# A change to a kernel

A Trainium2 kernel in raw Bass. Each change is traced through the code before it is run; then its result is given, and at the end why.

## The inputs

From the reference program:

~~~python
kernel_name = 'mk_gnn_preln_d4_gnn_r32_df30d0'
~~~

The reference program's inputs, by name, type and shape:

~~~text
x: float32 [3125, 64]
src: int32 [103125]
dst: int32 [103125]
edge_type_16: int32 [103125]
edge_weight: float32 [103125]
L0_gnn_W_key: float32 [64, 64]
L0_gnn_b_key: float32 [64]
L0_gnn_W_query: float32 [64, 64]
L0_gnn_b_query: float32 [64]
L0_gnn_W_value: float32 [64, 64]
L0_gnn_b_value: float32 [64]
L0_gnn_W_skip: float32 [64, 64]
L0_gnn_b_skip: float32 [64]
L1_gnn_W1_l: float32 [64, 128]
L1_gnn_b1: float32 [128]
L1_gnn_W1_r: float32 [64, 128]
L1_gnn_W2_l: float32 [128, 64]
L1_gnn_b2: float32 [64]
L1_gnn_W2_r: float32 [128, 64]
L2_gnn_weight: float32 [16, 64, 64]
~~~

## The kernel

This version passes the check below. Parts that the changes do not touch are left out, as marked.

~~~python
from contextlib import ExitStack
import concourse.bass as bass
from concourse import mybir
N = 3125
D = 64
HID = 128
E = 103125
R = 16
P = 128
BLOCKS = -(-N // P)
FULL_BLOCKS = N // P
TAIL = N - FULL_BLOCKS * P
NPAD = BLOCKS * P
GROUP = 8
SLOTS = 3
TILES = -(-E // (P * GROUP * SLOTS)) * GROUP * SLOTS
ITERS = TILES // (GROUP * SLOTS)
CHUNKS = -(-TILES // P)
COLS = CHUNKS * P
WINDOW = 2 * P
WINDOWS = (BLOCKS + 1) // 2
BANK = 512
ACC_BANKS = 4
CNT0 = 2 * WINDOWS * D
PER_BANK = BANK // P
TCHUNKS = -(-BLOCKS // PER_BANK)
EPS = 1e-5
PASSES = 7
FAR = 4096.0
STRIPE = 16
STRIPES = P // STRIPE
ALL_STRIPES = BLOCKS * STRIPES
CAP = 6
PAIRS = STRIPE * BLOCKS
RING = 5
ROUNDS = BLOCKS // RING
PACE = 2
LATE = ITERS // PACE
EARLY = BLOCKS - LATE
assert 0 < EARLY <= ITERS - BLOCKS and LATE * PACE == ITERS
def build(nc, x, src, dst, etype, weight, w_key, b_key, w_query, b_query, w_value, b_value,
# ... lines 42 to 46 left out
    ALU = mybir.AluOpType
    ACT = mybir.ActivationFunctionType
    AX = mybir.AxisListType
    ctx = ExitStack()
    with ctx:
        def sb(name, shape, dt=f32):
            return ctx.enter_context(nc.sbuf_tensor(name, shape, dt))
        def sem(name):
            return ctx.enter_context(nc.semaphore(name))
        def dram(name, shape, dt=f32):
            return nc.dram_tensor(name, shape, dt, kind="Internal").ap()
# ... lines 58 to 71 left out
        block_row = sb("block_row", [1, COLS], i32)
# ... lines 73 to 79 left out
        ones = sb("ones", [P, P])
# ... lines 81 to 88 left out
        X = sb("X", [P, BLOCKS, D])
        H = sb("H", [P, BLOCKS, D])
        dev = sb("dev", [P, BLOCKS, D])
        sq = sb("sq", [P, BLOCKS, D])
# ... lines 93 to 96 left out
        std = sb("std", [P, BLOCKS])
        rstd = sb("rstd", [P, BLOCKS])
        degree = sb("degree", [P, BLOCKS])
        rdeg = sb("rdeg", [P, BLOCKS])
        agg = sb("agg", [P, BLOCKS, D])
        light = sq
        planes = sb("planes", [P, BLOCKS, 3, D], bf16)
        hT = sb("hT", [D + 1, NPAD])
        ROWS = SLOTS * GROUP * D
        DESK = BLOCKS * 4 * D
        desk = sb("desk", [P, DESK + 4 * ROWS])
        proj = desk[:, 0:DESK].rearrange("p (b n) -> p b n", b=BLOCKS)
        own = proj[:, :, 0:2 * D]
        rel_out = desk[:, 0:4 * R * D].rearrange("p (k n) -> p k n", k=4)
        hot = desk[:, 0:SLOTS * GROUP * WINDOW].rearrange("p (s j w) -> p s j w", s=SLOTS, w=WINDOW)
        rows = desk[:, DESK:DESK + ROWS].rearrange("p (s j d) -> p s j d", s=SLOTS, d=D)
# ... lines 113 to 117 left out
        A = 8 * COLS
        BELOW = ALL_STRIPES + 1
        below = [desk[:, A + k * BELOW * CHUNKS:A + (k + 1) * BELOW * CHUNKS].rearrange("p (g j) -> p g j", j=CHUNKS) for k in range(2)]
        A += 2 * BELOW * CHUNKS
        ends_row = desk[0:1, A:A + 2 * COLS].rearrange("a (k t) -> a k t", k=2)
# ... lines 123 to 126 left out
        assert A + 2 * BELOW <= DESK + 4 * ROWS
        high_i, first_i = (desk[:, k * COLS:(k + 1) * COLS].bitcast(i32) for k in range(2))
        high_f, first_f, left_f, left2_f = (desk[:, k * COLS:(k + 1) * COLS] for k in range(2, 6))
        w_half = [desk[:, (6 * COLS + k * COLS // 2):(6 * COLS + (k + 1) * COLS // 2)].bitcast(bf16) for k in range(3)]
        check_row = desk[0:1, 8 * COLS:9 * COLS]
        check2_row = desk[0:1, 9 * COLS:10 * COLS]
        SPAN = WINDOWS * WINDOW
        A = 0
        BUILD = CAP * PAIRS + CAP * 4 * P + NPAD // 2 + 2 * NPAD
        arena = sb("arena", [P, BUILD])
        dst_col = arena[:, 0:COLS]
        to_col = arena[:, COLS:2 * COLS]
        w_col = arena[:, 2 * COLS:3 * COLS]
# ... lines 140 to 144 left out
        A = CAP * PAIRS
# ... lines 146 to 152 left out
        count_ring = arena[:, 0:RING * NPAD // 2].bitcast(bf16).rearrange("p (s b n) -> p s b n", s=RING, n=P)
# ... lines 154 to 163 left out
        row_i = agg[0:1, :, :].rearrange("a b d -> a (b d)")[:, 0:COLS].bitcast(i32)
        acc = ctx.enter_context(nc.psum_tensor("acc", [P, ACC_BANKS * BANK], f32))
        work = ctx.enter_context(nc.psum_tensor("work", [P, 4, BANK], f32))
        acc_blocks = acc[:, 0:BLOCKS * D].rearrange("p (b d) -> p b d", d=D)
        light_bank = [acc[:, k * BANK:(k + 1) * BANK] for k in range(ACC_BANKS)] + [work[:, k, :] for k in range(TCHUNKS - ACC_BANKS)]
        dense_bank = [work[:, k, :] for k in range(4)] + [acc[:, 0:BANK]]
# ... lines 170 to 172 left out
        fields_ready = sem("fields_ready")
        ends_ready = sem("ends_ready")
        edge_turned = sem("edge_turned")
        edge_copied = sem("edge_copied")
        below_ready, below_summed = sem("below_ready"), sem("below_summed")
        ends_stored, ends_loaded = sem("ends_stored"), sem("ends_loaded")
        setup_done = sem("setup_done")
        var_ready, std_ready = sem("var_ready"), sem("std_ready")
        node_ready = sem("node_ready")
        turned = sem("turned")
        turned_copied = sem("turned_copied")
        product = sem("product")
        product_copied = sem("product_copied")
# ... lines 186 to 189 left out
        acc_free = sem("acc_free")
# ... lines 191 to 200 left out
        weighted0, weighted = sem("weighted0"), sem("weighted")
        stripe_sum, stripe_taken = sem("stripe_sum"), sem("stripe_taken")
        count_full, count_stored = sem("count_full"), sem("count_stored")
        source_full = sem("source_full")
        light_turned, light_taken = sem("light_turned"), sem("light_taken")
        light_full, light_stored = sem("light_full"), sem("light_stored")
        planes_ready = sem("planes_ready")
        count_in = [sem(f"count_in{s}") for s in range(RING)]
        dense_sum, dense_taken = sem("dense_sum"), sem("dense_taken")
        light_in = [sem(f"light_in{s}") for s in range(RING)]
        light_used = [sem(f"light_used{s}") for s in range(RING)]
        staged = sem("staged")
        light_sum, light_copied = sem("light_sum"), sem("light_copied")
# ... lines 214 to 218 left out
        TURNS = ITERS + 1
        EDGE_FIELDS = 4
        FIELD_BANKS = -(-CHUNKS // PER_BANK)
        EDGE_BANKS = EDGE_FIELDS * FIELD_BANKS
        FULL_CHUNKS = E // (P * P)
        MORE = (E - FULL_CHUNKS * P * P) // P
        REST = E - FULL_CHUNKS * P * P - MORE * P
        GATE_BANKS = -(-BLOCKS // 2)
        SAGE1_BANKS = TCHUNKS
        SAGE2_BANKS = -(-BLOCKS // 4)
        REL_BANKS = 2 * BLOCKS
        SHARE = {1: [(0, 1, 2), (3, 4, 5), (6, 7)],
                 PACE: [(0, 1), (2, 3), (4,), (5, 6), (7,), ()]}
        NEAR = {0: 0, 3: 1}
        COUNTS, WEIGHTS = 0, 1
        def schedule(eng, p, iteration):
            if p == 0:
                with eng.Fori(0, BLOCKS) as i:
                    iteration(i, COUNTS, i, 0, 1)
                with eng.Fori(BLOCKS, BLOCKS + EARLY) as i:
                    iteration(i, WEIGHTS, i - BLOCKS, 0, 1)
                if BLOCKS + EARLY < ITERS:
                    with eng.Fori(BLOCKS + EARLY, ITERS) as i:
                        iteration(i, None, None, 0, 1)
            else:
                with eng.Fori(0, LATE) as r:
                    for u in range(PACE):
                        iteration(r * PACE + u, WEIGHTS, r + EARLY, u, PACE)
        block = ctx.enter_context(nc.Block())
        @block.sync
        def _(sp):
# ... lines 250 to 260 left out
            sp.wait_ge(ends_stored, 16)
            sp.dma_start(ends_row.rearrange("a k t -> a (k t)"), ends_d.rearrange("(a k) j q -> a (k j q)", a=1)).then_inc(ends_loaded, 16)
            def by_block(tab):
                return tab.rearrange("(b p) d -> p b d", p=P)
# ... lines 265 to 270 left out
                def store_lights(begin, end):
                    with sp.Fori(begin, end) as b:
                        sp.wait_ge(light_full, b + 1)
                        sp.sem_inc(store_turn, 1)
                        sp.dma_start(light_d[bass.ds(b, 1), :, :].rearrange("a p n -> (a p) n"), light_strip).then_inc(light_stored, 16)
# ... lines 276 to 323 left out
        def _(pool):
# ... lines 325 to 340 left out
            def gather(to, tab, idx, done):
                pool.indirect_dma_start(to, None, tab, bass.IndirectOffsetOnAxis(ap=idx, axis=0)).then_inc(done, 16)
            def near(p):
                q = NEAR[p]
                with pool.Fori(0, ITERS) as i:
                    for s in range(SLOTS):
                        pool.wait_ge(idx_ready[s], i + (q * TURNS + 1))
                        pool.wait_ge(slot_open[s], i + (q * TURNS + 1))
                        pool.sem_inc(slot_taken, 1)
                        for j in range(GROUP):
                            if p == 0:
                                gather(qv_rows[:, s, j, :], qv_tab, idx_slot[:, s, j:j + 1], gathered[s])
                                gather(key_rows[:, s, j, :], key_tab, key_slot[:, s, j:j + 1], gathered[s])
                            else:
                                gather(rows[:, s, j, :], rel_tab, idx_slot[:, s, j:j + 1], gathered[s])
            def everywhere(p):
                tab = (qv_tab, node_tab[1], node_tab[2], rel_tab, node_tab[4], node_tab[5], node_tab[6])[p]
                if p not in (0, 3):
                    pool.wait_ge(node_tab_stored, 16 * (1, 2, 3, 4, 5)[p - 1 if p < 3 else p - 2])
                with pool.Fori(0, TILES) as t:
                    pool.wait_ge(all_idx, t + (p * TILES + 1))
                    pool.sem_inc(slot_taken, 1)
                    gather((qv_rows if p == 0 else rows)[:, 0, 0, :], tab, idx_slot[:, 0, 0:1], all_rows[p])
                    if p == 0:
                        gather(key_rows[:, 0, 0, :], key_tab, key_slot[:, 0, 0:1], all_rows[p])
# ... lines 366 to 379 left out
        def _(vec):
            n = 0
            def done(last):
                nonlocal n
                last.then_inc(vec_step, 1)
                n += 1
                vec.wait_ge(vec_step, n)
            vec.memset(hT[D:D + 1, :], 1.0).then_inc(row_const, 1)
            vec.memset(b2_sb[:, :], 0.0).then_inc(row_const, 1)
            vec.wait_ge(edges_in, 12 * 16)
            vec.tensor_copy(src_f, src_raw)
            vec.tensor_copy(rel_f, et_raw)
            done(vec.tensor_copy(dst_f, dst_raw))
            vec.scalar_tensor_tensor(rel_f, src_f, float(R), rel_f, ALU.mult, ALU.add).then_inc(fields_ready, 1)
            vec.tensor_reduce(tile_min[:, :], dst_f, AX.X, ALU.min)
            done(vec.scalar_tensor_tensor(real_f, dst_f, float(NPAD), dst_f, ALU.is_lt, ALU.mult))
            done(vec.tensor_reduce(row_max[:, :], real_f, AX.X, ALU.max))
            vec.tensor_tensor(tile_max[:, :], row_max[:, :], tile_min[:, :], ALU.max).then_inc(ends_ready, 1)
            vec.wait_ge(ends_ready, 1)
            vec.wait_ge(pool_const, 14)
            for k, end in enumerate((tile_max, tile_min)):
                vec.tensor_tensor(below[k], end[:, :].unsqueeze(1).to_broadcast([P, BELOW, CHUNKS]),
                                  stripe0[:, :].unsqueeze(2).to_broadcast([P, BELOW, CHUNKS]), ALU.is_lt).then_inc(vec_step, 1)
                n += 1
            vec.wait_ge(vec_step, n)
            for k in range(2):
                vec.tensor_reduce(n_below[:, k, :], below[k], AX.X, ALU.add).then_inc(below_ready, 1)
            m = 0
            for field in (dst_col, to_col, rel_col[:, :], w_col):
                for c in range(FIELD_BANKS):
                    vec.wait_ge(edge_turned, m + 1)
                    size = min(PER_BANK, CHUNKS - PER_BANK * c) * P
                    vec.tensor_copy(field[:, c * BANK:c * BANK + size], work[:, m % 3, 0:size]).then_inc(edge_copied, 1)
                    m += 1
            vec.wait_ge(edge_turned, m + 1)
            vec.tensor_copy(ends_t, work[0:CHUNKS, m % 3, 0:2 * P].rearrange("p (k q) -> p k q", k=2)).then_inc(edge_copied, 1)
            m += 1
            vec.wait_ge(edge_copied, m)
# ... lines 418 to 425 left out
                done(vec.tensor_copy(w_half[k], left))
                done(vec.tensor_copy(w_plane[k][:, :], w_half[k]))
                if k < 2:
                    rest = (left_f, left2_f)[k]
                    done(vec.tensor_tensor(rest, left, w_plane[k][:, :], ALU.subtract))
                    left = rest
            for c in range(2):
                vec.wait_ge(edge_turned, m + 1)
                vec.tensor_scalar(first_i[:, c * COLS // 2:(c + 1) * COLS // 2], work[:, m % 3, 0:COLS // 2],
                                  float(N - 1), None, ALU.min).then_inc(edge_copied, 1)
                m += 1
            vec.wait_ge(edge_copied, m)
            done(vec.tensor_scalar(high_i, first_i, 7, None, ALU.arith_shift_right))
            done(vec.tensor_copy(first_f, high_i))
            vec.scalar_tensor_tensor(dst_loc[:, :], first_f, -float(P), dst_col, ALU.mult, ALU.add)
            vec.wait_ge(ends_loaded, 16)
            done(vec.tensor_scalar(row_i[:, :], ends_row[:, 0, :], float(N - 1), None, ALU.min))
            done(vec.tensor_scalar(block_row[:, :], row_i[:, :], 7, None, ALU.arith_shift_right))
            vec.tensor_tensor(check_row[:, 0:COLS - 1], ends_row[:, 1, 0:COLS - 1], ends_row[:, 0, 1:COLS], ALU.subtract)
            done(vec.tensor_tensor(check2_row, ends_row[:, 1, :], ends_row[:, 0, :], ALU.subtract))
            done(vec.tensor_reduce(found[:, 0:1], check_row[:, 0:COLS - 1], AX.X, ALU.max))
            done(vec.tensor_scalar(check_row, check2_row, -float(P), None, ALU.add))
            done(vec.tensor_reduce(found[:, 1:2], check_row, AX.X, ALU.max))
            vec.tensor_scalar(check_row, ends_row[:, 0, :], float(NPAD), None, ALU.is_lt)
            done(vec.tensor_scalar(check2_row, check2_row, 1.0, None, ALU.is_lt))
            done(vec.tensor_tensor(check_row, check_row, check2_row, ALU.mult))
            done(vec.tensor_reduce(found[:, 2:3], check_row, AX.X, ALU.max))
            vec.wait_ge(below_summed, 1)
            sums = work[0:1, 3, 0:2 * BELOW].rearrange("a (k g) -> a k g", k=2)
            done(vec.tensor_copy(n_below[0:1, :, :], sums))
            vec.tensor_copy(first_tile[:, :], n_below[0:1, 0, 0:ALL_STRIPES])
# ... lines 457 to 459 left out
            done(vec.tensor_reduce(worst[:, :], found[:, :], AX.X, ALU.max))
            vec.tensor_scalar(spread[:, :], worst[:, :], 0.0, None, ALU.is_gt).then_inc(setup_done, 1)
            vec.wait_ge(setup_done, 1)
            far = vec.value_load(spread[0:1, 0:1], min_val=0, max_val=1)
            wide = [P, BLOCKS, D]
            def layernorm(nth):
                done(vec.tensor_reduce(row_sum[:, :], X[:, :, :], AX.X, ALU.add))
                done(vec.tensor_scalar(mean[:, :], row_sum[:, :], 1.0 / D, None, ALU.mult))
                done(vec.tensor_tensor(dev[:, :, :], X[:, :, :], mean[:, :].unsqueeze(2).to_broadcast(wide), ALU.subtract))
                done(vec.tensor_tensor(sq[:, :, :], dev[:, :, :], dev[:, :, :], ALU.mult))
                done(vec.tensor_reduce(sq_sum[:, :], sq[:, :, :], AX.X, ALU.add))
                vec.tensor_scalar(var[:, :], sq_sum[:, :], 1.0 / D, EPS, ALU.mult, ALU.add).then_inc(var_ready, 1)
                vec.wait_ge(std_ready, nth)
                done(vec.reciprocal(rstd[:, :], std[:, :]))
                done(vec.tensor_tensor(dev[:, :, :], dev[:, :, :], rstd[:, :].unsqueeze(2).to_broadcast(wide), ALU.mult))
            def split(of):
                done(vec.tensor_copy(planes[:, :, 0, :], of))
                done(vec.tensor_tensor(dev[:, :, :], of, planes[:, :, 0, :], ALU.subtract))
                done(vec.tensor_copy(planes[:, :, 1, :], dev[:, :, :]))
                done(vec.tensor_tensor(sq[:, :, :], dev[:, :, :], planes[:, :, 1, :], ALU.subtract))
                vec.tensor_copy(planes[:, :, 2, :], sq[:, :, :]).then_inc(planes_ready, 1)
            def build_stripe(kind, b, k):
                g = b * STRIPES + k
                step = kind * ALL_STRIPES + k + 1
                t = vec.value_load(first_tile[0:1, bass.ds(g, 1)], min_val=0, max_val=COLS - CAP)
                vec.wait_ge(stripe_sum, b * STRIPES + step)
                vec.tensor_scalar(rel_pair[:, k % 2, :], pair_col[:, bass.ds(t, CAP)], pair0[:, bass.ds(g, 1)], None,
                                  ALU.subtract).then_inc(rel_ready, 1)
                for c in range(CAP):
                    last = vec.tensor_scalar(low_hot[:, k % 2, c, 0, :], iota_h[:, 0:P], low_col[:, bass.ds(t + c, 1)], None, ALU.is_equal)
                last.then_inc(low_ready, 1)
                vec.wait_ge(rel_ready, b * STRIPES + step)
                for c in range(CAP):
                    last = vec.tensor_scalar(pair_hot[:, k % 2, c, :], iota_h[:, :], rel_pair[:, k % 2, c:c + 1], None, ALU.is_equal)
                last.then_inc(build_hot[k % 2], 1)
                if kind == WEIGHTS:
                    vec.wait_ge(low_ready, b * STRIPES + step)
                    vec.tensor_tensor(low_hot[:, k % 2, :, 1, :], low_hot[:, k % 2, :, 0, :],
                                      w_plane[0][:, bass.ds(t, CAP)].unsqueeze(2).to_broadcast([P, CAP, P]), ALU.mult).then_inc(weighted0, 1)
            def near(p):
                q = NEAR[p]
                idx = rel_col if p == 3 else src_col
                ROWS16 = 16 * GROUP * (2 if p == 0 else 1)
                before = q * 2 * ITERS * 16 * GROUP
                def indices(s, t):
                    if p == 0:
                        vec.tensor_copy(key_slot[:, s, :], key_col[:, bass.ds(t, GROUP)])
                    vec.tensor_copy(idx_slot[:, s, :], idx[:, bass.ds(t, GROUP)]).then_inc(idx_ready[s], 1)
                def iteration(i, kind, b, u, pace):
                    for s in range(SLOTS):
                        vec.wait_ge(slot_open[s], i + (q * TURNS + 1))
                        for j in range(GROUP):
                            t = i * (SLOTS * GROUP) + (s * GROUP + j)
                            last = vec.tensor_scalar(hot[:, s, j, :], iota_w[:, :], dst_loc[:, bass.ds(t, 1)], None, ALU.is_equal)
                        if p:
                            last.then_inc(hot_ready[s], 1)
                        vec.wait_ge(gathered[s], i * ROWS16 + (before + ROWS16))
                        indices(s, i * (SLOTS * GROUP) + (SLOTS * GROUP + s * GROUP))
                        if p == 0:
                            vec.tensor_tensor(key_rows[:, s, :, :], key_rows[:, s, :, :],
                                              qv_rows[:, s, :, 0:D], ALU.add).then_inc(gate_in[s], 1)
                        if kind is not None:
                            for k in SHARE[pace][u * SLOTS + s]:
                                build_stripe(kind, b, k)
                        if p == 0:
                            vec.wait_ge(gate_out[s], i + 1)
                            vec.tensor_tensor(rows[:, s, :, :], key_rows[:, s, :, :],
                                              qv_rows[:, s, :, D:2 * D], ALU.mult).then_inc(hot_ready[s], 1)
                for s in range(SLOTS):
                    indices(s, s * GROUP)
                schedule(vec, p, iteration)
            def everywhere(p):
                idx = rel_col if p == 3 else key_col if p >= 4 else src_col
                to = to_col if p >= 4 else dst_col
                with vec.Fori(0, TILES) as t:
                    vec.wait_ge(all_open, t + (p * (TILES + 1) + 1))
                    if p == 0:
                        vec.tensor_copy(key_slot[:, 0, 0:1], key_col[:, bass.ds(t, 1)])
                    vec.tensor_copy(idx_slot[:, 0, 0:1], idx[:, bass.ds(t, 1)]).then_inc(all_idx, 1)
                    last = vec.tensor_scalar(wide_hot, iota_f, to[:, bass.ds(t, 1)],
                                             w_col[:, bass.ds(t, 1)] if p >= 4 else 1.0, ALU.is_equal, ALU.mult)
                    if p:
                        last.then_inc(all_hot, 1)
                    if p == 0:
                        vec.wait_ge(all_rows[p], t * 32 + 32)
                        vec.tensor_tensor(key_rows[:, 0, 0, :], key_rows[:, 0, 0, :],
                                          qv_rows[:, 0, 0, 0:D], ALU.add).then_inc(all_gate_in, 1)
                        vec.wait_ge(all_gate_out, t + 1)
                        vec.tensor_tensor(rows[:, 0, 0, :], key_rows[:, 0, 0, :],
                                          qv_rows[:, 0, 0, D:2 * D], ALU.mult).then_inc(all_hot, 1)
            def means(d):
                with vec.If(far == 0):
                    with vec.Fori(0, ROUNDS) as r:
                        for s in range(RING):
                            vec.wait_ge(dense_sum, r * RING + (d * BLOCKS + s + 1 + RING))
                            vec.tensor_reduce(agg[:, bass.ds(r * RING + s, 1), :].rearrange("p a f -> p (a f)"),
                                              dense_bank[s][:, 0:3 * D].rearrange("p (k f) -> p f k", k=3),
                                              AX.X, ALU.add).then_inc(dense_taken, 1)
                    vec.wait_ge(dense_taken, (d + 1) * BLOCKS + RING)
                    vec.tensor_tensor(agg[:, :, :], agg[:, :, :], rdeg[:, :].unsqueeze(2).to_broadcast(wide), ALU.mult).then_inc(acc_free, 1)
                with vec.Else():
                    everywhere(1 + d)
                    vec.wait_ge(acc_ready, 2 + d)
                    vec.tensor_tensor(agg[:, :, :], acc_blocks, rdeg[:, :].unsqueeze(2).to_broadcast(wide), ALU.mult).then_inc(acc_free, 1)
            vec.wait_ge(x_in, 32)
            layernorm(1)
            vec.tensor_scalar(H[:, :, :], dev[:, :, :], 0.0, None, ALU.max).then_inc(node_ready, 1)
            vec.wait_ge(product_copied, GATE_BANKS)
            done(vec.tensor_tensor(X[:, :, :], X[:, :, :], proj[:, :, 3 * D:4 * D], ALU.add))
            vec.wait_ge(table_stored, 32)
            with vec.If(far == 0):
                near(0)
            with vec.Else():
                everywhere(0)
            vec.sem_inc(dense_taken, RING)
            vec.wait_ge(acc_ready, 1)
            vec.tensor_scalar(degree[:, :], acc[:, CNT0:CNT0 + BLOCKS], 1.0, None, ALU.max)
            done(vec.tensor_tensor(X[:, :, :], X[:, :, :], acc_blocks, ALU.add))
            vec.reciprocal(rdeg[:, :], degree[:, :]).then_inc(acc_free, 1)
            vec.wait_ge(acc_free, 1)
            layernorm(2)
            vec.wait_ge(turned, TCHUNKS)
            vec.tensor_scalar(H[:, :, :], dev[:, :, :], 0.0, None, ALU.max).then_inc(node_ready, 1)
            vec.wait_ge(node_ready, 2)
            vec.sem_inc(node_tab_ready, 1)
# ... lines 585 to 588 left out
            split(own[:, :, 0:D])
            vec.wait_ge(turned, 3 * TCHUNKS)
            means(1)
            vec.wait_ge(acc_free, 3)
            done(vec.tensor_tensor(agg[:, :, :], agg[:, :, :], own[:, :, D:2 * D], ALU.add))
            vec.sem_inc(proj_taken, 1)
            done(vec.scalar_tensor_tensor(X[:, :, :], agg[:, :, :], 0.0, X[:, :, :], ALU.max, ALU.add))
            layernorm(3)
            vec.tensor_scalar(H[:, :, :], dev[:, :, :], 0.0, None, ALU.max).then_inc(node_ready, 1)
            for k in range(4):
                vec.wait_ge(rel_stored[k], 16 * len(range(k, BLOCKS, 4)))
# ... lines 600 to 605 left out
            layernorm(4)
            vec.wait_ge(turned, 4 * TCHUNKS)
            done(vec.tensor_scalar(H[:, :, :], dev[:, :, :], 0.0, None, ALU.max))
            vec.sem_inc(node_tab_ready, 1)
            vec.tensor_copy(light[:, :, :], H[:, :, :]).then_inc(acc_free, 1)
            vec.wait_ge(acc_free, 4)
            for d in range(3):
                with vec.If(far == 0):
# ... lines 614 to 629 left out
        def _(act):
# ... lines 631 to 647 left out
            def root(nth):
                act.wait_ge(var_ready, nth)
                act.activation(std[:, :], var[:, :], ACT.Sqrt).then_inc(std_ready, 1)
            def take_turned(nth, to):
                for c in range(TCHUNKS):
                    size = min(PER_BANK, BLOCKS - PER_BANK * c) * P
                    act.wait_ge(turned, nth * TCHUNKS + c + 1)
                    act.activation(to[0:D, c * BANK:c * BANK + size], work[0:D, c % 4, 0:size], ACT.Copy).then_inc(turned_copied, 1)
            def take_stripe(kind, b, k):
                if kind == COUNTS and k == 0:
                    act.wait_ge(count_stored, b * 16 + 16)
                act.wait_ge(stripe_sum, b * STRIPES + (kind * ALL_STRIPES + k + 3))
                strip = (count_strip, source_strip)[kind]
                act.activation(strip[:, :, k * STRIPE:(k + 1) * STRIPE], work[:, k % 2, 0:PAIRS].rearrange("p (n b) -> p b n", n=STRIPE),
                               ACT.Copy).then_inc(stripe_taken, 1)
            def weight_stripe(b, k):
                t = act.value_load(first_tile[0:1, bass.ds(b * STRIPES + k, 1)], min_val=0, max_val=COLS - CAP)
                act.wait_ge(low_ready, b * STRIPES + (ALL_STRIPES + k + 1))
                for c in range(CAP):
                    for m in range(1, 3):
                        last = act.activation(low_hot[:, k % 2, c, 1 + m, :], low_hot[:, k % 2, c, 0, :], ACT.Copy,
                                              scale=w_plane[m][:, bass.ds(t + c, 1)])
                last.then_inc(weighted, 1)
            def take_block(kind, b):
                take_stripe(kind, b, STRIPES - 1)
                act.wait_ge(stripe_taken, b * STRIPES + (kind * ALL_STRIPES + STRIPES + 2))
                if kind == COUNTS:
                    act.sem_inc(count_full, 1)
                    return
                act.sem_inc(source_full, 1)
                act.wait_ge(light_stored, b * 16 + 16)
                for c in range(TCHUNKS):
                    size = min(PER_BANK, BLOCKS - PER_BANK * c) * P
                    act.wait_ge(light_turned, b * TCHUNKS + (c + 1))
                    act.activation(light_strip[:, c * BANK:c * BANK + size], work[:, 2 + c % 2, 0:size], ACT.Copy).then_inc(light_taken, 1)
                act.wait_ge(light_taken, b * TCHUNKS + (TCHUNKS + 1))
                act.sem_inc(light_full, 1)
            def near(p):
                def iteration(i, kind, b, u, pace):
                    for s in range(SLOTS):
                        if p == 0:
                            act.wait_ge(gate_in[s], i + 1)
                            act.activation(key_rows[:, s, :, :], key_rows[:, s, :, :], ACT.Sigmoid).then_inc(gate_out[s], 1)
                        if kind is not None:
                            for k in SHARE[pace][u * SLOTS + s]:
                                if kind == WEIGHTS:
                                    weight_stripe(b, k)
                                if k:
                                    take_stripe(kind, b, k - 1)
                    if kind is not None and u == pace - 1:
                        take_block(kind, b)
                schedule(act, p, iteration)
            root(1)
            take_turned(0, hT)
            for c in range(GATE_BANKS):
                k = min(2, BLOCKS - 2 * c)
                act.wait_ge(product, c + 1)
# ... lines 705 to 744 left out
            with act.If(far == 0):
                for d in range(3):
                    act.wait_ge(acc_free, 4 + d)
                    cur = H if d == 0 else agg
                    with act.Fori(0, ROUNDS) as r:
                        for s in range(RING):
                            act.wait_ge(light_used[s], r + (d * ROUNDS + 1))
                            act.activation(stage[:, s, :], cur[:, bass.ds(r * RING + s, 1), :].rearrange("p a f -> p (a f)"), ACT.Copy).then_inc(staged, 1)
                    act.wait_ge(light_sum, d + 1)
                    for c in range(ACC_BANKS, TCHUNKS):
# ... lines 755 to 757 left out
        def _(pe):
# ... lines 759 to 762 left out
            for field in (dst_f, src_f, rel_f, w_raw):
                for c in range(FIELD_BANKS):
                    if m >= 3:
                        pe.wait_ge(edge_copied, m - 2)
                    for j in range(min(PER_BANK, CHUNKS - PER_BANK * c)):
                        last = pe.transpose(work[:, m % 3, j * P:(j + 1) * P], field[:, PER_BANK * c + j, :], ident[:, :])
                    last.then_inc(edge_turned, 1)
                    m += 1
                if m == 2 * FIELD_BANKS:
                    pe.wait_ge(below_ready, 2)
                    pe.matmul(work[0:1, 3, 0:2 * BELOW], ones[:, 0:1], n_below.rearrange("p k g -> p (k g)"), start=True, stop=True).then_inc(below_summed, 1)
            pe.wait_ge(edge_copied, m - 2)
            pe.wait_ge(ends_ready, 1)
            pe.transpose(work[0:CHUNKS, m % 3, 0:P], tile_min[:, :], ident[:, :])
            pe.transpose(work[0:CHUNKS, m % 3, P:2 * P], tile_max[:, :], ident[:, :]).then_inc(edge_turned, 1)
            m += 1
            pe.wait_ge(ends_loaded, 16)
            for c in range(2):
                pe.wait_ge(edge_copied, m - 2)
                pe.matmul(work[:, m % 3, 0:COLS // 2], ones[0:1, :], ends_row[:, 0, c * COLS // 2:(c + 1) * COLS // 2], start=True, stop=True).then_inc(edge_turned, 1)
                m += 1
            pe.wait_ge(edge_copied, m)
            pe.wait_ge(setup_done, 1)
            far = pe.value_load(spread[0:1, 0:1], min_val=0, max_val=1)
            def turn(nth, of):
                for c in range(TCHUNKS):
                    if c >= 4:
                        pe.wait_ge(turned_copied, nth * TCHUNKS + c - 3)
                    for j in range(min(PER_BANK, BLOCKS - PER_BANK * c)):
                        last = pe.transpose(work[0:D, c % 4, j * P:(j + 1) * P], of[:, PER_BANK * c + j, :], ident[:, :])
                    last.then_inc(turned, 1)
            def add(lhs, rhs, at):
                return pe.matmul(acc[:, at], lhs, rhs, start=False, stop=True, skip_group_check=True)
            def zero():
                for k in range(ACC_BANKS):
                    last = pe.matmul(acc[:, k * BANK:(k + 1) * BANK], zeros[:, 0:P], zeros[:, :], start=True, stop=True, skip_group_check=True)
                return last
            def finish():
                add(zeros[:, 0:P], zeros[:, 0:1], slice(ACC_BANKS * BANK - 1, ACC_BANKS * BANK)).then_inc(acc_ready, 1)
            def build_stripe(kind, b, k):
                pe.wait_ge(build_hot[k % 2], b * (STRIPES // 2) + (kind * ALL_STRIPES // 2 + k // 2 + 1))
                pe.wait_ge(stripe_taken, b * STRIPES + (kind * ALL_STRIPES + k + 1))
                planes_of = (0,)
                if kind == WEIGHTS:
                    pe.wait_ge(weighted0, b * STRIPES + (k + 1))
                    pe.wait_ge(weighted, b * STRIPES + (k + 1))
                    planes_of = (1, 2, 3)
                for c in range(CAP):
                    for m in planes_of:
                        last = pe.matmul(work[:, k % 2, 0:PAIRS], low_hot[:, k % 2, c, m, :], pair_hot[:, k % 2, c, :],
                                         start=c == 0 and m == planes_of[0], stop=c == CAP - 1 and m == planes_of[-1])
                last.then_inc(stripe_sum, 1)
            def turn_block(b, chunks):
                for c in chunks:
                    if c != 1:
                        pe.wait_ge(light_taken, b * TCHUNKS + max(c, 1))
                    for j in range(min(PER_BANK, BLOCKS - PER_BANK * c)):
                        last = pe.transpose(work[:, 2 + c % 2, j * P:(j + 1) * P], source_strip[:, PER_BANK * c + j, :], ident[:, :])
                    last.then_inc(light_turned, 1)
            def near(p):
                q = NEAR[p]
                zero().then_inc(slot_open[0], 1)
                for s in range(1, SLOTS):
                    pe.sem_inc(slot_open[s], 1)
                def iteration(i, kind, b, u, pace):
                    for s in range(SLOTS):
                        if kind is not None:
                            for k in SHARE[pace][u * SLOTS + s]:
                                build_stripe(kind, b, k)
                        pe.wait_ge(hot_ready[s], i + (q * ITERS + 1))
                        if p:
                            pe.wait_ge(gathered[s], i * (16 * GROUP) + (2 * ITERS + 1) * 16 * GROUP)
                        for j in range(GROUP):
                            t = i * (SLOTS * GROUP) + (s * GROUP + j)
                            to = pe.value_load(block_row[0:1, bass.ds(t, 1)], min_val=0, max_val=BLOCKS - 1)
                            for h in range(2):
                                lhs = hot[:, s, j, h * P:(h + 1) * P]
                                last = add(lhs, rows[:, s, j, :], bass.ds(to * D + h * D, D))
                                if p == 0:
                                    last = add(lhs, ones[:, 0:1], bass.ds(to + (CNT0 + h), 1))
                        last.then_inc(slot_open[s], 1)
                    if kind == WEIGHTS and u == pace - 1:
                        pe.wait_ge(source_full, b + 1)
                        turn_block(b, range(TCHUNKS))
                if p == 0:
                    pe.sem_inc(stripe_sum, 2)
                    pe.sem_inc(dense_sum, RING)
                else:
                    for s in range(RING):
                        pe.sem_inc(light_used[s], 1)
                schedule(pe, p, iteration)
                pe.wait_ge(light_taken, (EARLY if p == 0 else BLOCKS) * TCHUNKS + 1)
                finish()
            def everywhere(p):
                zero().then_inc(all_open, 1)
                with pe.Fori(0, TILES) as t:
                    pe.wait_ge(all_hot, t + (p * TILES + 1))
                    if p:
                        pe.wait_ge(all_rows[p], t * 16 + 16)
                    for b in range(2 * WINDOWS):
                        lhs = wide_hot[:, b * P:(b + 1) * P]
                        last = add(lhs, rows[:, 0, 0, :], slice(b * D, (b + 1) * D))
                        if p == 0:
                            last = add(lhs, ones[:, 0:1], slice(CNT0 + b, CNT0 + b + 1))
                    last.then_inc(all_open, 1)
                finish()
            def counts(d):
                pe.wait_ge(planes_ready, d + 1)
                with pe.Fori(0, ROUNDS) as r:
                    for s in range(RING):
                        pe.wait_ge(count_in[s], r * 16 + (d * ROUNDS * 16 + 16))
                        pe.wait_ge(dense_taken, r * RING + (d * BLOCKS + s + 1))
                        for h in range(BLOCKS):
                            last = pe.matmul(dense_bank[s][:, 0:3 * D], count_ring[:, s, h, :],
                                             planes[:, h, :, :].rearrange("p k f -> p (k f)"), start=h == 0, stop=h == BLOCKS - 1)
                        last.then_inc(dense_sum, 1)
                finish()
            def lights(d):
                for bank in light_bank:
                    pe.matmul(bank, zeros[:, 0:P], zeros[:, :], start=True, stop=True, skip_group_check=True)
                with pe.Fori(0, ROUNDS) as r:
                    for s in range(RING):
                        pe.wait_ge(light_in[s], r * 16 + (d * ROUNDS * 16 + 16))
                        pe.wait_ge(staged, r * RING + (d * BLOCKS + s + 1))
                        for c in range(TCHUNKS):
                            size = min(BANK, NPAD - BANK * c)
                            last = pe.matmul(light_bank[c][0:D, 0:size], stage[:, s, :], light_ring[s][:, c * BANK:c * BANK + size],
                                             start=False, stop=True, skip_group_check=True)
                        last.then_inc(light_used[s], 1)
                pe.matmul(light_bank[-1][0:D, BANK - 1:BANK], zeros[:, 0:D], zeros[:, 0:1], start=False, stop=True,
                          skip_group_check=True).then_inc(light_sum, 1)
                pe.wait_ge(light_copied, (d + 1) * TCHUNKS)
                for b in range(BLOCKS):
                    pe.transpose(acc[:, b * D:(b + 1) * D], hT[0:D, b * P:(b + 1) * P], ident[0:D, 0:D])
                finish()
            pe.wait_ge(weights_in, 15 * 16)
            pe.wait_ge(node_ready, 1)
            turn(0, H)
            pe.wait_ge(turned_copied, TCHUNKS)
            for c in range(GATE_BANKS):
                if c >= 4:
# ... lines 904 to 970 left out
_INS = ['x', 'src', 'dst', 'edge_type_16', 'edge_weight', 'L0_gnn_W_key', 'L0_gnn_b_key', 'L0_gnn_W_query', 'L0_gnn_b_query',
        'L0_gnn_W_value', 'L0_gnn_b_value', 'L0_gnn_W_skip', 'L0_gnn_b_skip', 'L1_gnn_W1_l', 'L1_gnn_b1', 'L1_gnn_W1_r',
        'L1_gnn_W2_l', 'L1_gnn_b2', 'L1_gnn_W2_r', 'L2_gnn_weight']
def kernel(**inputs):
# ... lines 975 to 980 left out
    for name in _INS:
        a = _np.ascontiguousarray(inputs[name])
        arrays[f"in_{name}_dram"] = a
        args.append(nc.dram_tensor(f"in_{name}_dram", a.shape, _mybir.dt.from_np(a.dtype), kind="ExternalInput").ap())
    args.append(nc.dram_tensor("out_0_dram", (N, D), _mybir.dt.float32, kind="ExternalOutput").ap())
# ... lines 986 to 989 left out
~~~

## The check

Each version is built for the chip and then run in the instruction-level simulator with its race detector on. The run must end, and the outputs must be finite and agree with the reference within bounds. A version can fail by a data race, a semaphore race, a deadlock, NaN or inf, wrong values, a read of memory that it has not written, or a refusal by the build. The simulator fills memory that was never written with NaN and refuses most reads of bytes that still belong to an earlier tile.

## Change 1, to the kernel above

~~~diff
--- before.py
+++ after.py
@@ -100,7 +100,8 @@
         rdeg = sb("rdeg", [P, BLOCKS])
         agg = sb("agg", [P, BLOCKS, D])
         light = sq
-        planes = sb("planes", [P, BLOCKS, 3, D], bf16)
+        planes = sb("planes", [P, BLOCKS, 3 * D + 2], bf16)
+        plane = [planes[:, :, k * D:(k + 1) * D] for k in range(3)]
         hT = sb("hT", [D + 1, NPAD])
         ROWS = SLOTS * GROUP * D
         DESK = BLOCKS * 4 * D
@@ -130,6 +131,7 @@
         w_half = [desk[:, (6 * COLS + k * COLS // 2):(6 * COLS + (k + 1) * COLS // 2)].bitcast(bf16) for k in range(3)]
         check_row = desk[0:1, 8 * COLS:9 * COLS]
         check2_row = desk[0:1, 9 * COLS:10 * COLS]
+        group_row = desk[0:1, 10 * COLS:11 * COLS]
         SPAN = WINDOWS * WINDOW
         A = 0
         BUILD = CAP * PAIRS + CAP * 4 * P + NPAD // 2 + 2 * NPAD
@@ -176,6 +178,7 @@
         edge_copied = sem("edge_copied")
         below_ready, below_summed = sem("below_ready"), sem("below_summed")
         ends_stored, ends_loaded = sem("ends_stored"), sem("ends_loaded")
+        group_ready = sem("group_ready")
         setup_done = sem("setup_done")
         var_ready, std_ready = sem("var_ready"), sem("std_ready")
         node_ready = sem("node_ready")
@@ -227,7 +230,7 @@
         SAGE1_BANKS = TCHUNKS
         SAGE2_BANKS = -(-BLOCKS // 4)
         REL_BANKS = 2 * BLOCKS
-        SHARE = {1: [(0, 1, 2), (3, 4, 5), (6, 7)],
+        SHARE = {1: [(0, 1, 2, 3), (4, 5, 6, 7), ()],
                  PACE: [(0, 1), (2, 3), (4,), (5, 6), (7,), ()]}
         NEAR = {0: 0, 3: 1}
         COUNTS, WEIGHTS = 0, 1
@@ -385,6 +388,7 @@
                 n += 1
                 vec.wait_ge(vec_step, n)
             vec.memset(hT[D:D + 1, :], 1.0).then_inc(row_const, 1)
+            vec.memset(planes[:, :, 3 * D:], 1.0)
             vec.memset(b2_sb[:, :], 0.0).then_inc(row_const, 1)
             vec.wait_ge(edges_in, 12 * 16)
             vec.tensor_copy(src_f, src_raw)
@@ -429,6 +433,9 @@
                     rest = (left_f, left2_f)[k]
                     done(vec.tensor_tensor(rest, left, w_plane[k][:, :], ALU.subtract))
                     left = rest
+            vec.wait_ge(ends_loaded, 16)
+            vec.tensor_copy(group_row.rearrange("a (g j) -> a g j", j=GROUP),
+                            ends_row[:, 0, :].rearrange("a (g j) -> a g j", j=GROUP)[:, :, 0:1].to_broadcast([1, COLS // GROUP, GROUP])).then_inc(group_ready, 1)
             for c in range(2):
                 vec.wait_ge(edge_turned, m + 1)
                 vec.tensor_scalar(first_i[:, c * COLS // 2:(c + 1) * COLS // 2], work[:, m % 3, 0:COLS // 2],
@@ -438,16 +445,17 @@
             done(vec.tensor_scalar(high_i, first_i, 7, None, ALU.arith_shift_right))
             done(vec.tensor_copy(first_f, high_i))
             vec.scalar_tensor_tensor(dst_loc[:, :], first_f, -float(P), dst_col, ALU.mult, ALU.add)
-            vec.wait_ge(ends_loaded, 16)
-            done(vec.tensor_scalar(row_i[:, :], ends_row[:, 0, :], float(N - 1), None, ALU.min))
+            done(vec.tensor_scalar(row_i[:, :], group_row, float(N - 1), None, ALU.min))
             done(vec.tensor_scalar(block_row[:, :], row_i[:, :], 7, None, ALU.arith_shift_right))
             vec.tensor_tensor(check_row[:, 0:COLS - 1], ends_row[:, 1, 0:COLS - 1], ends_row[:, 0, 1:COLS], ALU.subtract)
-            done(vec.tensor_tensor(check2_row, ends_row[:, 1, :], ends_row[:, 0, :], ALU.subtract))
+            done(vec.tensor_scalar(check2_row, ends_row[:, 0, :], float(NPAD), None, ALU.is_lt))
             done(vec.tensor_reduce(found[:, 0:1], check_row[:, 0:COLS - 1], AX.X, ALU.max))
-            done(vec.tensor_scalar(check_row, check2_row, -float(P), None, ALU.add))
+            done(vec.tensor_tensor(check_row, ends_row[:, 1, :], group_row, ALU.subtract))
+            done(vec.tensor_tensor(check_row, check_row, check2_row, ALU.mult))
+            done(vec.tensor_scalar(check_row, check_row, -float(P), None, ALU.add))
             done(vec.tensor_reduce(found[:, 1:2], check_row, AX.X, ALU.max))
-            vec.tensor_scalar(check_row, ends_row[:, 0, :], float(NPAD), None, ALU.is_lt)
-            done(vec.tensor_scalar(check2_row, check2_row, 1.0, None, ALU.is_lt))
+            done(vec.tensor_tensor(check_row, ends_row[:, 1, :], ends_row[:, 0, :], ALU.subtract))
+            done(vec.tensor_scalar(check_row, check_row, 1.0, None, ALU.is_lt))
             done(vec.tensor_tensor(check_row, check_row, check2_row, ALU.mult))
             done(vec.tensor_reduce(found[:, 2:3], check_row, AX.X, ALU.max))
             vec.wait_ge(below_summed, 1)
@@ -473,11 +481,11 @@
                 done(vec.reciprocal(rstd[:, :], std[:, :]))
                 done(vec.tensor_tensor(dev[:, :, :], dev[:, :, :], rstd[:, :].unsqueeze(2).to_broadcast(wide), ALU.mult))
             def split(of):
-                done(vec.tensor_copy(planes[:, :, 0, :], of))
-                done(vec.tensor_tensor(dev[:, :, :], of, planes[:, :, 0, :], ALU.subtract))
-                done(vec.tensor_copy(planes[:, :, 1, :], dev[:, :, :]))
-                done(vec.tensor_tensor(sq[:, :, :], dev[:, :, :], planes[:, :, 1, :], ALU.subtract))
-                vec.tensor_copy(planes[:, :, 2, :], sq[:, :, :]).then_inc(planes_ready, 1)
+                done(vec.tensor_copy(plane[0], of))
+                done(vec.tensor_tensor(dev[:, :, :], of, plane[0], ALU.subtract))
+                done(vec.tensor_copy(plane[1], dev[:, :, :]))
+                done(vec.tensor_tensor(sq[:, :, :], dev[:, :, :], plane[1], ALU.subtract))
+                vec.tensor_copy(plane[2], sq[:, :, :]).then_inc(planes_ready, 1)
             def build_stripe(kind, b, k):
                 g = b * STRIPES + k
                 step = kind * ALL_STRIPES + k + 1
@@ -547,19 +555,28 @@
                         vec.wait_ge(all_gate_out, t + 1)
                         vec.tensor_tensor(rows[:, 0, 0, :], key_rows[:, 0, 0, :],
                                           qv_rows[:, 0, 0, D:2 * D], ALU.mult).then_inc(all_hot, 1)
+            def invert():
+                done(vec.tensor_scalar(degree[:, :], degree[:, :], 1.0, None, ALU.max))
+                done(vec.reciprocal(rdeg[:, :], degree[:, :]))
             def means(d):
                 with vec.If(far == 0):
                     with vec.Fori(0, ROUNDS) as r:
                         for s in range(RING):
                             vec.wait_ge(dense_sum, r * RING + (d * BLOCKS + s + 1 + RING))
+                            if d == 0:
+                                vec.tensor_copy(degree[:, bass.ds(r * RING + s, 1)], dense_bank[s][:, 3 * D:3 * D + 1])
                             vec.tensor_reduce(agg[:, bass.ds(r * RING + s, 1), :].rearrange("p a f -> p (a f)"),
                                               dense_bank[s][:, 0:3 * D].rearrange("p (k f) -> p f k", k=3),
                                               AX.X, ALU.add).then_inc(dense_taken, 1)
                     vec.wait_ge(dense_taken, (d + 1) * BLOCKS + RING)
+                    if d == 0:
+                        invert()
                     vec.tensor_tensor(agg[:, :, :], agg[:, :, :], rdeg[:, :].unsqueeze(2).to_broadcast(wide), ALU.mult).then_inc(acc_free, 1)
                 with vec.Else():
                     everywhere(1 + d)
                     vec.wait_ge(acc_ready, 2 + d)
+                    if d == 0:
+                        invert()
                     vec.tensor_tensor(agg[:, :, :], acc_blocks, rdeg[:, :].unsqueeze(2).to_broadcast(wide), ALU.mult).then_inc(acc_free, 1)
             vec.wait_ge(x_in, 32)
             layernorm(1)
@@ -573,9 +590,8 @@
                 everywhere(0)
             vec.sem_inc(dense_taken, RING)
             vec.wait_ge(acc_ready, 1)
-            vec.tensor_scalar(degree[:, :], acc[:, CNT0:CNT0 + BLOCKS], 1.0, None, ALU.max)
-            done(vec.tensor_tensor(X[:, :, :], X[:, :, :], acc_blocks, ALU.add))
-            vec.reciprocal(rdeg[:, :], degree[:, :]).then_inc(acc_free, 1)
+            vec.tensor_copy(degree[:, :], acc[:, CNT0:CNT0 + BLOCKS])
+            vec.tensor_tensor(X[:, :, :], X[:, :, :], acc_blocks, ALU.add).then_inc(acc_free, 1)
             vec.wait_ge(acc_free, 1)
             layernorm(2)
             vec.wait_ge(turned, TCHUNKS)
@@ -685,6 +701,8 @@
             def near(p):
                 def iteration(i, kind, b, u, pace):
                     for s in range(SLOTS):
+                        if kind is not None and u * SLOTS + s == pace * SLOTS - 1:
+                            take_block(kind, b)
                         if p == 0:
                             act.wait_ge(gate_in[s], i + 1)
                             act.activation(key_rows[:, s, :, :], key_rows[:, s, :, :], ACT.Sigmoid).then_inc(gate_out[s], 1)
@@ -694,8 +712,6 @@
                                     weight_stripe(b, k)
                                 if k:
                                     take_stripe(kind, b, k - 1)
-                    if kind is not None and u == pace - 1:
-                        take_block(kind, b)
                 schedule(act, p, iteration)
             root(1)
             take_turned(0, hT)
@@ -776,10 +792,10 @@
             pe.transpose(work[0:CHUNKS, m % 3, 0:P], tile_min[:, :], ident[:, :])
             pe.transpose(work[0:CHUNKS, m % 3, P:2 * P], tile_max[:, :], ident[:, :]).then_inc(edge_turned, 1)
             m += 1
-            pe.wait_ge(ends_loaded, 16)
+            pe.wait_ge(group_ready, 1)
             for c in range(2):
                 pe.wait_ge(edge_copied, m - 2)
-                pe.matmul(work[:, m % 3, 0:COLS // 2], ones[0:1, :], ends_row[:, 0, c * COLS // 2:(c + 1) * COLS // 2], start=True, stop=True).then_inc(edge_turned, 1)
+                pe.matmul(work[:, m % 3, 0:COLS // 2], ones[0:1, :], group_row[:, c * COLS // 2:(c + 1) * COLS // 2], start=True, stop=True).then_inc(edge_turned, 1)
                 m += 1
             pe.wait_ge(edge_copied, m)
             pe.wait_ge(setup_done, 1)
@@ -812,8 +828,9 @@
                         last = pe.matmul(work[:, k % 2, 0:PAIRS], low_hot[:, k % 2, c, m, :], pair_hot[:, k % 2, c, :],
                                          start=c == 0 and m == planes_of[0], stop=c == CAP - 1 and m == planes_of[-1])
                 last.then_inc(stripe_sum, 1)
-            def turn_block(b, chunks):
-                for c in chunks:
+            def turn_block(b):
+                pe.wait_ge(source_full, b + 1)
+                for c in range(TCHUNKS):
                     if c != 1:
                         pe.wait_ge(light_taken, b * TCHUNKS + max(c, 1))
                     for j in range(min(PER_BANK, BLOCKS - PER_BANK * c)):
@@ -829,21 +846,16 @@
                         if kind is not None:
                             for k in SHARE[pace][u * SLOTS + s]:
                                 build_stripe(kind, b, k)
+                        if kind == WEIGHTS and u * SLOTS + s == pace * SLOTS - 1:
+                            turn_block(b)
                         pe.wait_ge(hot_ready[s], i + (q * ITERS + 1))
                         if p:
                             pe.wait_ge(gathered[s], i * (16 * GROUP) + (2 * ITERS + 1) * 16 * GROUP)
+                        b0 = pe.value_load(block_row[0:1, bass.ds(i * (SLOTS * GROUP) + s * GROUP, 1)], min_val=0, max_val=BLOCKS - 1)
                         for j in range(GROUP):
-                            t = i * (SLOTS * GROUP) + (s * GROUP + j)
-                            to = pe.value_load(block_row[0:1, bass.ds(t, 1)], min_val=0, max_val=BLOCKS - 1)
                             for h in range(2):
-                                lhs = hot[:, s, j, h * P:(h + 1) * P]
-                                last = add(lhs, rows[:, s, j, :], bass.ds(to * D + h * D, D))
-                                if p == 0:
-                                    last = add(lhs, ones[:, 0:1], bass.ds(to + (CNT0 + h), 1))
+                                last = add(hot[:, s, j, h * P:(h + 1) * P], rows[:, s, j, :], bass.ds(b0 * D + h * D, D))
                         last.then_inc(slot_open[s], 1)
-                    if kind == WEIGHTS and u == pace - 1:
-                        pe.wait_ge(source_full, b + 1)
-                        turn_block(b, range(TCHUNKS))
                 if p == 0:
                     pe.sem_inc(stripe_sum, 2)
                     pe.sem_inc(dense_sum, RING)
@@ -868,13 +880,13 @@
                 finish()
             def counts(d):
                 pe.wait_ge(planes_ready, d + 1)
+                COLUMNS = 3 * D + (1 if d == 0 else 0)
                 with pe.Fori(0, ROUNDS) as r:
                     for s in range(RING):
                         pe.wait_ge(count_in[s], r * 16 + (d * ROUNDS * 16 + 16))
                         pe.wait_ge(dense_taken, r * RING + (d * BLOCKS + s + 1))
                         for h in range(BLOCKS):
-                            last = pe.matmul(dense_bank[s][:, 0:3 * D], count_ring[:, s, h, :],
-                                             planes[:, h, :, :].rearrange("p k f -> p (k f)"), start=h == 0, stop=h == BLOCKS - 1)
+                            last = pe.matmul(dense_bank[s][:, 0:COLUMNS], count_ring[:, s, h, :], planes[:, h, 0:COLUMNS], start=h == 0, stop=h == BLOCKS - 1)
                         last.then_inc(dense_sum, 1)
                 finish()
             def lights(d):
~~~

### Trace

1. Hunks in order.
- `planes` becomes `[P, BLOCKS, 3 * D + 2]` bf16, with views `plane[k]`.
- `group_row` is a new slice of `desk`, columns 10*COLS to 11*COLS, partition 0. `group_ready` is a new semaphore.
- `SHARE[1]` goes from 3/3/2 stripes per slot to 4/4/0.
- A memset of 1.0 fills columns 192 and 193 of `planes`.
- `group_row` is filled from `ends_row`. `row_i`, the checks and the PE broadcast use it.
- `split` writes `plane[k]`.
- `invert()` is new and uses `done`. `means(0)` copies a degree column in the If branch and calls `invert()` in both branches.
- After pass 0, `degree` is a plain copy and the reciprocal is gone.
- `take_block` (ACT) and `turn_block` (PE) move to the start of the last slot.
- PE `near` loads one block number per group and drops the count matmuls. `counts(0)` uses 193 columns.

2. Constants. BLOCKS=25, TILES=816, ITERS=34, CHUNKS=7, COLS=896, TCHUNKS=7, EARLY=8, LATE=17, DESK=6400, ROWS=1536, BELOW=201.

3. Does `group_row` overlap live bytes? It covers floats 8960..9856. `below[1]` covers 8575..9982 and `ends_row` starts at 9982. `check_row` is 7168..8064 and `check2_row` is 8064..8960. Only `below[1]` is shared. Its last reader is the reduce that increments `below_ready`. The vector queue later waits on `edge_turned` past the field at which PE waited `below_ready` for 2. The overlap is dead by then.

4. Could the earlier `vec.wait_ge(ends_loaded, 16)` form a cycle? SP needs the stored ends, and `ends_t` is copied before the wait. The old PE also needed `ends_loaded` before the first broadcast product. The vector copy then raises `group_ready`, PE passes, and `edge_turned` follows. Lines 250-260 are left out, but the dependency on `ends_loaded` already preceded the same point. No cycle appears.

5. Do the group tests hold? Tile 806 is padding in group 100 (tiles 800..807). `check2_row` is 0 there, so the product is 0 and the test value is -128. For a real tile, max minus group minimum of at most 128, plus an offset of at most 127, is at most 255, inside the 256-wide window. About 1024 edges per group at 33 per node span some 31 nodes. Block 24 with h=1 ends at acc column 1664, below 2048. The values are right.

6. Stripes with four per slot. `stripe_sum` starts at 2. Vector stripe 2 of block 0 waits for 3, so for stripe 0 summed. PE stripe 2 waits `stripe_taken` for 3. `take_block`'s wait for `STRIPES + 2` fits a preset of 2, whose line is left out. ACT takes stripe 0 at k=1, before it needs stripe 2. PE stripe 3 needs stripe 1 taken, which happens at k=2. In slot 1, ACT at k=4 takes stripe 3 before PE stripe 5 needs it. Each step has its supplier earlier on the other queue.

7. Last slot. ACT `take_block` takes stripe 7, which PE built in slot 1 ahead of `hot_ready[1]`. It raises `source_full` and waits `light_turned`. PE at slot 2 runs `turn_block` before `hot_ready[2]`. The vector queue waits `gate_out[2]`, which ACT supplies after `take_block`. The vector slot 1 work that PE needs is already finished. For pace 2 the index is 5, whose share is `()`, after stripe 7 in index 4. The turn uses work banks 2 and 3, guarded by `light_taken` as before. No cycle.

8. The 193-column product fits a 512-column bank. Column 192 of `planes` was memset long before `planes_ready`. `degree` is written one column at a time, each copy ahead of the reduce that raises `dense_taken`, and the wait for 30 precedes `invert()`. The degree arithmetic is right: a count row times ones sums to the degree. In the near case the count area of acc is zero-filled by `zero()`, so the copy after pass 0 reads written data.

9. What does `done` do inside the branches? Its body is `last.then_inc(vec_step, 1)`, `n += 1`, `vec.wait_ge(vec_step, n)`. `n` is a Python counter that advances while the code is emitted. The semaphore advances only when the instruction executes. `invert()` calls `done` twice, and `means(0)` calls `invert()` once under `vec.If(far == 0)` and once under `vec.Else()`. Both bodies are emitted. Let n0 be the value on entry. The If body emits waits for n0+1 and n0+2. The Else body emits waits for n0+3 and n0+4. After the pair, `n` is n0+4.

10. Run with far = 0. The semaphore goes to n0+1 and n0+2, both waits pass, and Else is skipped. The semaphore holds n0+2. The next `done` in the common path is at the latest the first in `split(own[:, :, 0:D])`: `done(vec.tensor_copy(plane[0], of))`. It raises `vec_step` to n0+3 and waits for n0+5. The next increment is behind that wait on the same queue. It never arrives.

11. Does anything repair the count? Every printed `vec_step` increment is on the vector queue, in `done` or in the `below` loop before setup. The old branch bodies `near`, `everywhere` and `means` contain no `done`, so none needed balancing. The old reciprocal sat outside the branches, with `acc_free`. Lines 585-588 are left out; they must hold the call `means(0)`, since `means(1)` follows and expects `dense_sum` past the first 25. No changed line adjusts `n`.

12. Run with far = 1 instead. The Else body waits for n0+3 after its first increment, with the semaphore at n0+1. That also blocks for ever. The stall is on either path.

13. Consequences: the vector queue stops, `planes_ready` never reaches 2, PE stays in `counts(1)` and the output is never written.

14. Weighing. Layout, the group tests, the moved turns and the count column all close. The mismatch between emitted and executed `done` calls is certain on every schedule and is met before any output exists. The forecast is a hang just after the first mean aggregation.

Verdict before the run: it deadlocks (chance of passing: 3 in 100).

### Result

The version deadlocked.

~~~text
DeadlockException: Deadlock detected!
simulate(): machine quiescent with 17 timeline(s) still parked — deadlock:
  core 0 I-184: parked on SemWait { wait: SyncWait { sync_type: semaphore, id: 173, ant_name: Some("dense_sum"), wait_mode: sem_ge_reg, wait_value: None, wait_reg: Some("SP_tmp_181") }, receive_overhead_ns: 0 }
  core 0 I-2883: parked on SemWait { wait: SyncWait { sync_type: semaphore, id: 105, ant_name: Some("vec_step"), wait_mode: sem_ge_imm, wait_value: Some(59), wait_reg: None }, receive_overhead_ns: 7 }
  core 0 I-5104: parked on SemWait { wait: SyncWait { sync_type: semaphore, id: 116, ant_name: Some("var_ready"), wait_mode: sem_ge_imm, wait_value: Some(3), wait_reg: None }, receive_overhead_ns: 8 }
[cut]
~~~

## Trying a fix

Steps 9 and 10 found it: `vec_step` is parked at 59, two increments short, after both copies of `invert()` advanced `n`. The parked `dense_sum` and `var_ready` 3 are consequences. `n` must restart at the If branch's entry value for Else, so either path counts two.

~~~diff
--- before.py
+++ after.py
@@ -560,4 +560,6 @@
                 done(vec.reciprocal(rdeg[:, :], degree[:, :]))
             def means(d):
+                nonlocal n
+                entry = n
                 with vec.If(far == 0):
                     with vec.Fori(0, ROUNDS) as r:
@@ -574,4 +576,5 @@
                     vec.tensor_tensor(agg[:, :, :], agg[:, :, :], rdeg[:, :].unsqueeze(2).to_broadcast(wide), ALU.mult).then_inc(acc_free, 1)
                 with vec.Else():
+                    n = entry
                     everywhere(1 + d)
                     vec.wait_ge(acc_ready, 2 + d)
~~~

Each emitted branch of `means(0)` now waits for entry+1 and entry+2, and the common path continues from entry+2, which is what either branch raises at run time. For `means(1)` the reset changes nothing. No instruction, byte or semaphore is added. The remaining risk is a fault hidden behind the stall, chiefly in `near(3)` with its moved `take_block` and `turn_block`; their waits close on the printed lines, so a pass is likely. Chance of passing: 88 in 100.

The patched version passed the check.

The run confirms the repair on the path it took; no run of the far path is printed, and the patched version was not run on a chip. The patch cures the fault, adds no order and keeps the whole change. "are consequences" is only likely for `dense_sum`, whose wait is in left-out lines. "their waits close on the printed lines" also rests on starting counts in left-out lines. No other printed `done` sits inside a branch.

## Why change 1 failed

`n` counts the `vec_step` increments that are emitted; `vec_step` counts those that execute. Without a reset of `n` or increments that balance the paths, the two agree only where every emitted increment executes exactly once, so without such balancing each body under `If`/`Else` must start from the count on entry, and `n` must end where either path leaves the semaphore. The rule comes from the code. Before the change no printed branch body held a `done`, and the reciprocal stood in the common path with `acc_free`. The Trainium skill's page "Debugging Trainium Hangs" lists unsatisfiable semaphore waits as a cause of hangs, so a chip would stall too (not run).

The trace in hindsight. The forecast was right, and steps 9 and 10 decided it. The far = 1 stall of step 12 was not run. Step 3 compared `group_row` with the printed views of `desk` alone, step 6 rested on an unprinted preset of `stripe_taken`, step 4 partly on left-out SP lines, step 11 on the unseen `means(0)` call, and step 13's place for PE is a guess. The patched version keeps the layout, group tests and moved turns unchanged, and its pass settles the doubts of steps 3, 4 and 6 for the path that the check took; the far path and step 13's place for PE stay open.

To carry over. When a helper that advances a Python counter and waits for its value is newly called inside `If`/`Else` bodies, compare increments emitted with increments executed on each path, then test the waits inside each body and the first wait after the branches.
